# Rearranging the setup products over the PSUM banks of the second score buffer and renumbering their semaphore, in a raw GroupNorm + attention kernel

A Trainium2 kernel in raw Bass, reviewed for correctness before it was run.

## The reference

~~~python
import numpy as np
import jax
import jax.numpy as jnp
def _softmax(x, axis=-1):
    return jax.nn.softmax(x, axis=axis)
def _gelu(x):
    return jax.nn.gelu(x, approximate=True)
def _silu(x):
    return jax.nn.silu(x)
def _sigmoid(x):
    return jax.nn.sigmoid(x)
def _layernorm(x, axis=-1, eps=1e-05):
    m = jnp.mean(x, axis=axis, keepdims=True)
    v = jnp.var(x, axis=axis, keepdims=True)
    return (x - m) / jnp.sqrt(v + eps)
def _scatter_add(tgt, idx, src, axis=0):
    return tgt.at[idx].add(src)
def _segment_sum(src, seg, n):
    return jax.ops.segment_sum(src, seg, n)
kernel_name = 'mk_conv_seq_d1_conv_nchw256_r2_398f8d'
def setup_inputs(seed: int=0):
    np.random.seed(seed)
    _w = jnp.asarray
    def _rec_inputs():
        import jax
        import jax.numpy as jnp
        _gk = jax.random.key(seed)
        x = -0.0002928 + 1 * jax.random.normal(jax.random.fold_in(_gk, 1), (4, 128, 32, 32), jnp.float32)
        return x
    x = _rec_inputs()
    def _L0_conv_setup():
        import jax, jax.numpy as jnp
        import numpy as np
        EPS = 1e-05
        N_GROUPS = 4
        key = jax.random.key(seed)
        ks = jax.random.split(key, 4)
        B, C, H, W = (4, 128, 32, 32)
        x = jax.random.normal(ks[0], (B, C, H, W), dtype=jnp.float32)
        gn_gamma = jnp.ones((C,), dtype=jnp.float32)
        gn_beta = jnp.zeros((C,), dtype=jnp.float32)
        w_qkv = jax.random.normal(ks[1], (3 * C, C), dtype=jnp.float32) / np.sqrt(C)
        b_qkv = jnp.zeros((3 * C,), dtype=jnp.float32)
        w_out = jax.random.normal(ks[2], (C, C), dtype=jnp.float32) / np.sqrt(C)
        b_out = jnp.zeros((C,), dtype=jnp.float32)
        return {'x': x, 'gn_gamma': gn_gamma, 'gn_beta': gn_beta, 'w_qkv': w_qkv, 'b_qkv': b_qkv, 'w_out': w_out, 'b_out': b_out}
    _L0_conv_all = _L0_conv_setup()
    _L0_conv_in = {k: v for k, v in _L0_conv_all.items() if k in ('gn_gamma', 'gn_beta', 'w_qkv', 'b_qkv', 'w_out', 'b_out')}
    del _L0_conv_all
    return {'x': x, 'L0_conv_gn_gamma': _L0_conv_in['gn_gamma'], 'L0_conv_gn_beta': _L0_conv_in['gn_beta'], 'L0_conv_w_qkv': _L0_conv_in['w_qkv'], 'L0_conv_b_qkv': _L0_conv_in['b_qkv'], 'L0_conv_w_out': _L0_conv_in['w_out'], 'L0_conv_b_out': _L0_conv_in['b_out']}
def reference(x, L0_conv_gn_gamma, L0_conv_gn_beta, L0_conv_w_qkv, L0_conv_b_qkv, L0_conv_w_out, L0_conv_b_out):
    import jax
    import jax.numpy as jnp
    def _L0_conv_ref(x, gn_gamma, gn_beta, w_qkv, b_qkv, w_out, b_out):
        import jax, jax.numpy as jnp
        import numpy as np
        EPS = 1e-05
        N_GROUPS = 4
        B, C, H, W = x.shape
        N = H * W
        xg = x.reshape(B, N_GROUPS, C // N_GROUPS, H, W)
        mu = xg.mean(axis=(2, 3, 4), keepdims=True)
        var = xg.var(axis=(2, 3, 4), keepdims=True)
        y = ((xg - mu) * jax.lax.rsqrt(var + EPS)).reshape(B, C, H, W)
        y = y * gn_gamma[None, :, None, None] + gn_beta[None, :, None, None]
        qkv = jnp.einsum('bchw,dc->bdhw', y, w_qkv) + b_qkv[None, :, None, None]
        q, k, v = jnp.split(qkv, 3, axis=1)
        q = q.reshape(B, C, N).transpose(0, 2, 1)
        k = k.reshape(B, C, N)
        v = v.reshape(B, C, N).transpose(0, 2, 1)
        scores = jnp.einsum('bnc,bcm->bnm', q, k) * C ** (-0.5)
        w = jax.nn.softmax(scores, axis=-1)
        a = jnp.einsum('bnm,bmc->bnc', w, v)
        a = a.transpose(0, 2, 1).reshape(B, C, H, W)
        out = jnp.einsum('bchw,dc->bdhw', a, w_out) + b_out[None, :, None, None]
        return x + out
    def _gn(v, G=32, eps=1e-05):
        B_, C_, H_, W_ = v.shape
        g = v.reshape(B_, G, C_ // G, H_, W_)
        m = jnp.mean(g, axis=(2, 3, 4), keepdims=True)
        s = jnp.var(g, axis=(2, 3, 4), keepdims=True)
        return ((g - m) / jnp.sqrt(s + eps)).reshape(v.shape)
    def _ln_c(v, eps=1e-06):
        m = jnp.mean(v, axis=1, keepdims=True)
        s = jnp.var(v, axis=1, keepdims=True)
        return (v - m) / jnp.sqrt(s + eps)
    def _ln_t(v, eps=1e-05):
        m = jnp.mean(v, axis=-1, keepdims=True)
        s = jnp.var(v, axis=-1, keepdims=True)
        return (v - m) / jnp.sqrt(s + eps)
    def _to_tokens(v):
        B_, C_, H_, W_ = v.shape
        return v.reshape(B_, C_, H_ * W_).transpose(0, 2, 1)
    def _from_tokens(t, like):
        B_, C_, H_, W_ = like.shape
        return t.transpose(0, 2, 1).reshape(B_, C_, H_, W_)
    x = _L0_conv_ref(x, L0_conv_gn_gamma, L0_conv_gn_beta, L0_conv_w_qkv, L0_conv_b_qkv, L0_conv_w_out, L0_conv_b_out)
    return x
_drawn_inputs = setup_inputs
def setup_inputs(seed=0):
    import zlib
    import numpy as np
    out = dict(_drawn_inputs(seed))
    spreads = {'L0_conv_gn_gamma': (1.0, 0.2),
     'L0_conv_gn_beta': (0.0, 0.1),
     'L0_conv_b_qkv': (0.0, 0.1),
     'L0_conv_b_out': (0.0, 0.1)}
    factors = {}
    for name, (base, spread) in spreads.items():
        noise = np.random.default_rng([zlib.crc32(name.encode()), seed]).standard_normal(out[name].shape)
        drawn = base * np.exp(spread * noise) if base else spread * noise
        out[name] = jnp.asarray(drawn.astype(out[name].dtype))
    for name, factor in factors.items():
        out[name] = (out[name] * factor).astype(out[name].dtype)
    return out
~~~

## The kernel before

This version failed with a data race:

~~~text
PsumBankConflict: PSUM bank conflict (core 0): Activation READ(scores) and the earlier PE WRITE(scores) both use PSUM bank 2, partitions 0-31, and nothing orders them: the earlier instruction is PE instruction #40 and engine Activation is only synchronized with PE instructions through #36. Two engines may not access one 2048-byte PSUM bank within the same 32-partition quadrant at the same time, reads included and whether or not their bytes overlap (here partitions 0-127 on PE and 0-127 on Activation): the bank is one single-ported RAM per partition and the hardware does not arbitrate. On trn2 the NEFF runs to completion and NRT reports TRAINIUM_NC_ERROR_TYPE_PSUM_COLLISION (NRT_EXEC_COMPLETED_WITH_ERR, code 1004), a colliding read can return corrupted data and a colliding Activation or DVE write is mostly dropped; measured for every pairing of a PE write, an Activation read or write and a DVE read or write in one block, clean across quadrants and across banks. Order the two with a semaphore wait, or put them on different banks. (neuron-cc's scheduler fences such pairs, in a pass concourse does not run; Tile serializes the accesses to each PSUM bank.)
Prior Instruction I-1046 :  PE Matmult wait:S[bias_product_ready]>=1 out=[dt.float32@scores_set+1411:[[2048, 128], [1, 1]]] in=[dt.float32@bias_product_set:[[1, 128], [1, 1]], dt.float32@ones_set:[[128, 128], [1, 128]]] start_tensor_calc=True stop_tensor_calc=True tile_size=(128, 128) tile_position=(0, 0)  update:S[folds_done]++1
[cut]
~~~

~~~python
import concourse.bass as bass
from concourse import mybir
from contextlib import ExitStack
def attention_kernel(nc, x, vectors, weights, out):
    fp32 = mybir.dt.float32
    fp32r = mybir.dt.float32r
    ALU = mybir.AluOpType
    ACT = mybir.ActivationFunctionType
    AX = mybir.AxisListType
    BATCHES, C, H, W = x.shape
    N = H * W
    GROUPS = 4
    CG = C // GROUPS
    EPS = 1e-5
    SCALE = float(C) ** -0.5
    HALF = 512
    HALVES = N // HALF
    BLOCKS = N // 128
    QB = HALF // 128
    KT = N // 128
    RING = 4
    FIRST = 128
    SPLIT = 640
    JOBS = 5
    Z0, V0, V1, Z1, V2 = range(JOBS)
    JOB_SLOT = {4: Z0, 5: V0, 6: V1, 7: Z1}
    V_TILES = {V0: (0, 3), V1: (3, 6), V2: (6, 8)}
    V_NO = {V0: 0, V1: 1, V2: 2}
    VW = C + 2
    x_v = x.rearrange("b c h w -> b c (h w)")
    out_v = out.rearrange("b c h w -> b c (h w)")
    ctx = ExitStack()
    with ctx:
        def sb(name, shape, dt=fp32):
            return ctx.enter_context(nc.sbuf_tensor(name, shape, dt))
        def ps(name, shape):
            return ctx.enter_context(nc.psum_tensor(name, shape, fp32))
        def sem(name):
            return ctx.enter_context(nc.semaphore(name))
        xs = sb("xs", [C, BATCHES, N])
        vecs = sb("vecs", [C, 6])
        GAMMA, BETA, BQ, BK, BV, BOUT = (vecs[:, i:i + 1] for i in range(6))
        ws = sb("ws", [128, 4, C])
        WQ_T, WK_T, WV, WOUT_T = (ws[:, i, :] for i in range(4))
        blank = sb("blank", [128, 256], fp32r)
        ident = sb("ident", [128, 128])
        ones = sb("ones", [128, 128])
        group_mean = sb("group_mean", [128, 128])
        minus_mean = sb("minus_mean", [128, 128])
        minus_half = sb("minus_half", [128, BATCHES])
        centring = sb("centring", [128, 128])
        wqk = sb("wqk", [128, 2, C])
        fold_hi, fold_lo = sb("fold_hi", [C, C], fp32r), sb("fold_lo", [C, C], fp32r)
        wv_out = sb("wv_out", [C, VW])
        bias_product = sb("bias_product", [C, 1])
        z_bias = sb("z_bias", [C, 1])
        bias_score = sb("bias_score", [128, 1])
        out_bias = sb("out_bias", [C, 1])
        stats = sb("stats", [C, BATCHES * HALVES, 6])
        mean_var = sb("mean_var", [C, BATCHES, 2])
        spread = sb("spread", [C, BATCHES])
        var_eps = sb("var_eps", [C, BATCHES])
        rstd = sb("rstd", [C, BATCHES])
        norm_a = sb("norm_a", [C, BATCHES])
        norm_b = sb("norm_b", [C, BATCHES])
        y = sb("y", [C, 2, N])
        y_hi, y_lo = sb("y_hi", [C, 2, N], fp32r), sb("y_lo", [C, 2, N], fp32r)
        z_hi, z_lo = sb("z_hi", [C, 2, N], fp32r), sb("z_lo", [C, 2, N], fp32r)
        v_hi, v_lo = sb("v_hi", [128, 2, KT, C], fp32r), sb("v_lo", [128, 2, KT, C], fp32r)
        key_bias = sb("key_bias", [128, 2, BLOCKS])
        neg_max = sb("neg_max", [128, BLOCKS])
        shift = sb("shift", [128, BLOCKS])
        row_sum = sb("row_sum", [128, BLOCKS])
        inv_sum = sb("inv_sum", [128, BLOCKS])
        probs = sb("probs", [128, RING, N])
        pt_hi = sb("pt_hi", [128, 2, KT, HALF], fp32r)
        pt_lo = sb("pt_lo", [128, 2, KT, HALF], fp32r)
        result = sb("result", [C, 2, HALF])
        scores = ps("scores", [128, 2, N])
        turned = ps("turned", [128, 2, HALF])
        mixed = ps("mixed", [C, HALF])
        projected = ps("projected", [128, HALF])
        DEV, MINUS_MEAN, VARIANCE = 0, 8, 16
        setup = scores[:, 1, :]
        SET_W, SET_V, SET_OUT, SET_Z, SET_U, SET_S, SET_G = 0, 256, 384, 385, 386, 387, 512
        s_x = [[sem(f"x_loaded_{b}_{h}") for h in range(HALVES if b < 2 else 1)] for b in range(BATCHES)]
        s_w = sem("weights_loaded")
        s_vecs = sem("vectors_loaded")
        s_blank = sem("blank_made")
        s_const = sem("constants_made")
        s_step = sem("dve_step")
        s_means = sem("channel_means_ready")
        s_gmean = sem("group_means_ready")
        s_spread = sem("channel_spreads_ready")
        s_gvar = sem("group_variances_ready")
        s_var_eps = sem("variance_eps_ready")
        s_rstd = sem("rstd_ready")
        s_norm = sem("norm_ready")
        s_bias_product = sem("bias_product_ready")
        s_w_turned = sem("weights_turned")
        s_wqk = sem("turned_weights_copied")
        s_folded = sem("folds_done")
        s_fold_hi = sem("fold_head_ready")
        s_fold_lo = sem("fold_tail_ready")
        s_setup = sem("setup_vectors_ready")
        s_y0 = sem("first_y_pieces_ready")
        s_y0_rest = sem("first_y_last_piece_ready")
        s_y0_hi = sem("first_y_head_pieces_ready")
        s_y0_lo = sem("first_y_tail_pieces_ready")
        s_y0_lo_rest = sem("first_y_tail_last_piece_ready")
        s_z0 = sem("first_z_pieces_projected")
        s_z0_hi = sem("first_z_head_pieces_ready")
        s_z0_lo = sem("first_z_tail_pieces_ready")
        s_v0 = sem("first_v_projected")
        s_v0_hi = sem("first_v_head_ready")
        s_v0_lo = sem("first_v_tail_ready")
        s_y = sem("y_ready")
        s_y_hi = sem("y_head_ready")
        s_y_lo = sem("y_tail_ready")
        s_pj = sem("projected_ready")
        s_pj_hi = sem("projection_head_ready")
        s_pj_lo = sem("projection_tail_ready")
        s_key_bias = sem("key_bias_ready")
        s_scores = sem("scores_ready")
        s_max = sem("max_ready")
        s_shift = sem("shift_ready")
        s_exp = sem("exp_ready")
        s_inv = sem("inv_sum_ready")
        s_probs = sem("probs_normalised")
        s_turned = sem("probs_turned")
        s_pt_hi = sem("turned_head_ready")
        s_pt_lo = sem("turned_tail_ready")
        s_mixed = sem("mixed_chunk_done")
        s_result = sem("result_ready")
        s_stored = [sem("stored_even"), sem("stored_odd")]
        block_ctx = ctx.enter_context(nc.Block())
        def after(b, i, k):
            return (b, i + k) if i + k < BLOCKS else (b + 1, i + k - BLOCKS)
        def job_count(b, job):
            return JOBS * (b - 1) + job + 1
        def pt_count(b, i, j):
            return 2 * (BLOCKS * b + i) + j + 1
        @block_ctx.sync
        def _(sp):
            sp.dma_start(xs[:, 0, 0:HALF], x_v[0, :, 0:HALF]).then_inc(s_x[0][0], 16)
            sp.dma_start(ws[:, :, :], weights.rearrange("p (t c) -> p t c", t=4)).then_inc(s_w, 16)
            for h in range(HALVES):
                half = slice(h * HALF, (h + 1) * HALF)
                sp.dma_start(xs[:, 1, half], x_v[1, :, half]).then_inc(s_x[1][h], 16)
            for b in range(2, BATCHES):
                sp.dma_start(xs[:, b, :], x_v[b]).then_inc(s_x[b][0], 16)
            for b in range(BATCHES):
                for g in range(HALVES):
                    sp.wait_ge(s_result, HALVES * b + g + 1)
                    sp.dma_start(out_v[b, :, g * HALF:(g + 1) * HALF], result[:, g, :]).then_inc(s_stored[g], 16)
            for g in range(HALVES):
                sp.wait_ge(s_stored[g], 16 * BATCHES)
        @block_ctx.gpsimd
        def _(pool):
            pool.memset(ident[:, :], 0.0).then_inc(s_const, 1)
            pool.memset(group_mean[:, :], 0.0).then_inc(s_const, 1)
            pool.memset(minus_half[:, :], -0.5).then_inc(s_const, 1)
            pool.memset(ones[:, :], 1.0).then_inc(s_const, 1)
            pool.wait_ge(s_const, 4)
            pool.affine_select(out=ident[:, :], in_=ident[:, :], compare_op=ALU.not_equal, fill=1.0,
                               base=0, pattern=[[-1, 128]], channel_multiplier=1).then_inc(s_const, 1)
            for g in range(GROUPS):
                pool.wait_ge(s_const, 5 + g)
                pool.memset(group_mean[g * CG:(g + 1) * CG, g * CG:(g + 1) * CG], 1.0 / CG).then_inc(s_const, 1)
            pool.wait_ge(s_const, 5 + GROUPS)
            pool.tensor_tensor(centring[:, :], ident[:, :], group_mean[:, :], ALU.subtract).then_inc(s_const, 1)
            pool.tensor_scalar(minus_mean[:, :], group_mean[:, :], -1.0, None, ALU.mult).then_inc(s_const, 1)
            def rstd_of(lo, hi, n):
                pool.wait_ge(s_var_eps, n)
                pool.tensor_tensor(rstd[:, lo:hi], var_eps[:, lo:hi], minus_half[:, lo:hi],
                                   ALU.pow).then_inc(s_rstd, 1)
            def y_tail(b, h):
                half = slice(h * HALF, (h + 1) * HALF)
                pool.wait_ge(s_y, b)
                pool.wait_ge(s_y_hi, b)
                pool.tensor_tensor(y_lo[:, b % 2, half], y[:, b % 2, half], y_hi[:, b % 2, half].bitcast(fp32),
                                   ALU.subtract).then_inc(s_y_lo, 1)
            def normalise(b, i):
                pool.wait_ge(s_inv, BLOCKS * b + i + 1)
                pool.tensor_scalar(probs[:, i % RING, :], probs[:, i % RING, :], inv_sum[:, i:i + 1], 1.0,
                                   ALU.mult, ALU.mult).then_inc(s_probs, 1)
            pool.wait_ge(s_vecs, 16)
            pool.tensor_tensor(bias_product[:, :], BQ, BK, ALU.mult).then_inc(s_bias_product, 1)
            rstd_of(0, 1, 1)
            rest = slice(SPLIT, N)
            pool.wait_ge(s_norm, 1)
            pool.tensor_scalar(y[:, 0, rest], xs[:, 0, rest], norm_a[:, 0:1], norm_b[:, 0:1],
                               ALU.mult, ALU.add).then_inc(s_y0_rest, 1)
            pool.wait_ge(s_y0_rest, 1)
            pool.wait_ge(s_y0_hi, 3)
            pool.tensor_tensor(y_lo[:, 0, rest], y[:, 0, rest], y_hi[:, 0, rest].bitcast(fp32),
                               ALU.subtract).then_inc(s_y0_lo_rest, 1)
            normalise(0, 0)
            normalise(0, 1)
            for b in range(BATCHES):
                for i in range(BLOCKS):
                    behind = 0 < b < BATCHES - 1 and i == 3
                    if behind:
                        y_tail(b + 1, 0)
                    if after(b, i, 2)[0] < BATCHES:
                        normalise(*after(b, i, 2))
                    if behind:
                        y_tail(b + 1, 1)
                    if b == 0 and i == 1:
                        rstd_of(1, 2, 2)
                    if b == 1 and i == 1:
                        rstd_of(2, BATCHES, 3)
                    if b == 0 and i == 2:
                        pool.wait_ge(s_norm, 2)
                        pool.tensor_scalar(y[:, 1, :], xs[:, 1, :], norm_a[:, 1:2], norm_b[:, 1:2],
                                           ALU.mult, ALU.add).then_inc(s_y, 1)
                    if b == 0 and i == 3:
                        y_tail(1, 0)
                        y_tail(1, 1)
        @block_ctx.scalar
        def _(act):
            act.dma_start(xs[:, 0, HALF:N], x_v[0, :, HALF:N]).then_inc(s_x[0][1], 16)
            act.dma_start(vecs[:, :], vectors).then_inc(s_vecs, 16)
            def y_head(b):
                act.wait_ge(s_y, b)
                act.activation(y_hi[:, b % 2, :], y[:, b % 2, :], ACT.Copy).then_inc(s_y_hi, 1)
            def projection_head(b, job):
                act.wait_ge(s_pj, job_count(b, job))
                if job in V_TILES:
                    lo, hi = V_TILES[job]
                    act.activation(v_hi[:, b % 2, lo:hi, :],
                                   projected[:, 0:(hi - lo) * VW].rearrange("p (t c) -> p t c", c=VW)[:, :, 0:C],
                                   ACT.Copy).then_inc(s_pj_hi, 1)
                else:
                    half = slice(0, HALF) if job == Z0 else slice(HALF, N)
                    act.activation(z_hi[:, b % 2, half], projected[:, :], ACT.Identity,
                                   bias=z_bias[:, :]).then_inc(s_pj_hi, 1)
            def exponentials(b, i):
                act.wait_ge(s_shift, BLOCKS * b + i + 1)
                if BLOCKS * b + i >= RING:
                    act.wait_ge(s_turned, 2 * (BLOCKS * b + i - RING + 1))
                act.activation(probs[:, i % RING, :], scores[:, i % 2, :], ACT.Exp,
                               bias=shift[:, i:i + 1], accum_out=row_sum[:, i:i + 1]).then_inc(s_exp, 1)
            def turned_heads(b, i):
                g = i // QB
                if i % QB == 0 and HALVES * b + g >= 2:
                    act.wait_ge(s_mixed, QB * (HALVES * b + g - 1))
                for j in range(2):
                    act.wait_ge(s_turned, pt_count(b, i, j))
                    act.activation(pt_hi[:, g, j * 4:(j + 1) * 4, i % QB * 128:(i % QB + 1) * 128],
                                   turned[:, j, :].rearrange("p (k n) -> p k n", n=128),
                                   ACT.Copy).then_inc(s_pt_hi, 1)
            act.wait_ge(s_w_turned, 1)
            act.activation(wqk[:, :, :], setup[:, SET_W:SET_W + 2 * C].rearrange("p (t c) -> p t c", c=C),
                           ACT.Copy).then_inc(s_wqk, 1)
            act.wait_ge(s_folded, 1)
            act.activation(fold_hi[:, :], setup[:, SET_G:SET_G + C], ACT.Copy, scale=SCALE).then_inc(s_fold_hi, 1)
            act.wait_ge(s_norm, 1)
            for piece in (slice(0, FIRST), slice(FIRST, SPLIT)):
                act.activation(y_hi[:, 0, piece], xs[:, 0, piece], ACT.Identity, scale=norm_a[:, 0:1],
                               bias=norm_b[:, 0:1]).then_inc(s_y0_hi, 1)
            act.wait_ge(s_folded, 2)
            act.activation(z_bias[:, :], setup[:, SET_Z:SET_Z + 1], ACT.Copy, scale=SCALE).then_inc(s_setup, 1)
            act.wait_ge(s_z0, 1)
            act.wait_ge(s_setup, 1)
            act.activation(z_hi[:, 0, 0:FIRST], projected[:, 0:FIRST], ACT.Identity,
                           bias=z_bias[:, :]).then_inc(s_z0_hi, 1)
            act.activation(y_hi[:, 0, SPLIT:N], xs[:, 0, SPLIT:N], ACT.Identity, scale=norm_a[:, 0:1],
                           bias=norm_b[:, 0:1]).then_inc(s_y0_hi, 1)
            act.wait_ge(s_z0, 2)
            act.activation(z_hi[:, 0, FIRST:HALF], turned[:, 0, FIRST:HALF], ACT.Identity,
                           bias=z_bias[:, :]).then_inc(s_z0_hi, 1)
            def first_value_heads(job, bank):
                lo, hi = V_TILES[job]
                act.wait_ge(s_v0, V_NO[job] + 1)
                act.activation(v_hi[:, 0, lo:hi, :],
                               bank[:, 0:(hi - lo) * VW].rearrange("p (t c) -> p t c", c=VW)[:, :, 0:C],
                               ACT.Copy).then_inc(s_v0_hi, 1)
            act.wait_ge(s_folded, 3)
            act.activation(wv_out[:, 0:C], setup[:, SET_V:SET_V + C], ACT.Copy).then_inc(s_setup, 1)
            act.activation(wv_out[:, C:C + 1], setup[:, SET_U:SET_U + 1], ACT.Copy, scale=SCALE).then_inc(s_setup, 1)
            act.activation(bias_score[:, :], setup[:, SET_S:SET_S + 1], ACT.Copy, scale=SCALE).then_inc(s_setup, 1)
            act.activation(out_bias[:, :], setup[:, SET_OUT:SET_OUT + 1], ACT.Identity, bias=BOUT).then_inc(s_setup, 1)
            first_value_heads(V0, turned[:, 1, :])
            exponentials(0, 0)
            act.wait_ge(s_z0, 3)
            act.activation(z_hi[:, 0, HALF:N], mixed[:, :], ACT.Identity, bias=z_bias[:, :]).then_inc(s_z0_hi, 1)
            exponentials(0, 1)
            first_value_heads(V1, projected)
            for b in range(BATCHES):
                last = b + 1 == BATCHES
                for i in range(BLOCKS):
                    turned_heads(b, i)
                    if i == 0 and b > 0:
                        projection_head(b, V2)
                    if i == 0 and b == 0:
                        first_value_heads(V2, projected)
                    if i in JOB_SLOT and not last:
                        projection_head(b + 1, JOB_SLOT[i])
                    if after(b, i, 2)[0] < BATCHES:
                        exponentials(*after(b, i, 2))
                    if i == 2 and not last:
                        y_head(b + 1)
        @block_ctx.vector
        def _(dve):
            steps_done = [0]
            def step(ins):
                steps_done[0] += 1
                ins.then_inc(s_step, 1)
            def half_stats(b, h):
                dve.wait_ge(s_x[b][h if b < 2 else 0], 16)
                step(dve.bn_stats(stats[:, b * HALVES + h, :], xs[:, b, h * HALF:(h + 1) * HALF]))
            def channel_stats(lo, hi):
                dve.wait_ge(s_step, steps_done[0])
                for b in range(lo, hi):
                    dve.bn_aggr(mean_var[:, b, :], stats[:, b * HALVES:(b + 1) * HALVES, :]
                                .rearrange("p a k -> p (a k)")).then_inc(s_means, 1)
            def channel_spreads(lo, hi, matmuls, sums):
                dve.wait_ge(s_gmean, matmuls)
                dve.wait_ge(s_means, hi)
                for b in range(lo, hi):
                    deviation = sums[:, DEV + b:DEV + b + 1]
                    dve.scalar_tensor_tensor(out=spread[:, b:b + 1], in0=deviation, scalar=deviation,
                                             in1=mean_var[:, b, 1:2], op0=ALU.mult, op1=ALU.add).then_inc(s_spread, 1)
            def variances(lo, hi, n, sums):
                dve.wait_ge(s_gvar, n)
                dve.tensor_scalar(var_eps[:, lo:hi], sums[:, VARIANCE + lo:VARIANCE + hi], EPS, None,
                                  ALU.add).then_inc(s_var_eps, 1)
            def coefficients(lo, hi, n, minus_means):
                dve.wait_ge(s_rstd, n)
                dve.wait_ge(s_gmean, 2 * n)
                step(dve.tensor_scalar(norm_a[:, lo:hi], rstd[:, lo:hi], GAMMA, None, ALU.mult))
                dve.wait_ge(s_step, steps_done[0])
                for b in range(lo, hi):
                    dve.scalar_tensor_tensor(out=norm_b[:, b:b + 1],
                                             in0=minus_means[:, MINUS_MEAN + b:MINUS_MEAN + b + 1],
                                             scalar=norm_a[:, b:b + 1], in1=BETA, op0=ALU.mult,
                                             op1=ALU.add).then_inc(s_norm, 1)
            def normalised(b):
                dve.wait_ge(s_norm, b + 1)
                if b >= 2:
                    dve.wait_ge(s_pj, job_count(b - 1, Z0))
                dve.tensor_scalar(y[:, b % 2, :], xs[:, b, :], norm_a[:, b:b + 1], norm_b[:, b:b + 1],
                                  ALU.mult, ALU.add).then_inc(s_y, 1)
            def value_tiles(job, bank):
                lo, hi = V_TILES[job]
                return bank[:, 0:(hi - lo) * VW].rearrange("p (t c) -> p t c", c=VW)
            def key_biases(b, job, bank):
                lo, hi = V_TILES[job]
                dve.tensor_scalar(key_bias[:, b % 2, lo:hi], value_tiles(job, bank)[:, :, C], bias_score[:, :], None,
                                  ALU.add).then_inc(s_key_bias, 1)
            def value_tails(b, job, bank, s_lo):
                lo, hi = V_TILES[job]
                dve.tensor_tensor(v_lo[:, b % 2, lo:hi, :], value_tiles(job, bank)[:, :, 0:C],
                                  v_hi[:, b % 2, lo:hi, :].bitcast(fp32), ALU.subtract).then_inc(s_lo, 1)
            def projection_tail(b, job):
                dve.wait_ge(s_pj_hi, job_count(b, job))
                if job in V_TILES:
                    key_biases(b, job, projected)
                    value_tails(b, job, projected, s_pj_lo)
                else:
                    half = slice(0, HALF) if job == Z0 else slice(HALF, N)
                    dve.scalar_tensor_tensor(out=z_lo[:, b % 2, half], in0=projected[:, :], scalar=z_bias[:, :],
                                             in1=z_hi[:, b % 2, half].bitcast(fp32), op0=ALU.add,
                                             op1=ALU.subtract).then_inc(s_pj_lo, 1)
            def first_z_tail(n, bank, lo, hi):
                dve.wait_ge(s_z0_hi, n)
                dve.scalar_tensor_tensor(out=z_lo[:, 0, lo:hi], in0=bank, scalar=z_bias[:, :],
                                         in1=z_hi[:, 0, lo:hi].bitcast(fp32), op0=ALU.add,
                                         op1=ALU.subtract).then_inc(s_z0_lo, 1)
            def maximum(b, i):
                n = BLOCKS * b + i
                dve.wait_ge(s_scores, n + 1)
                dve.tensor_reduce(neg_max[:, i:i + 1], scores[:, i % 2, :], AX.X, ALU.max,
                                  negate=True).then_inc(s_max, 1)
                bias = key_bias[:, b % 2, i:i + 1]
                if n == 0:
                    dve.wait_ge(s_setup, 5)
                    first_key_biases(V0, turned[:, 1, :])
                dve.wait_ge(s_key_bias, 3 * b + min(i // 3, 2) + 1)
                dve.wait_ge(s_max, n + 1)
                dve.tensor_scalar(shift[:, i:i + 1], neg_max[:, i:i + 1], bias, bias, ALU.subtract,
                                  ALU.add).then_inc(s_shift, 1)
            def inverse_sum(b, i):
                dve.wait_ge(s_exp, BLOCKS * b + i + 1)
                dve.reciprocal(inv_sum[:, i:i + 1], row_sum[:, i:i + 1]).then_inc(s_inv, 1)
            def turned_tails(b, i):
                g = i // QB
                for j in range(2):
                    dve.wait_ge(s_pt_hi, pt_count(b, i, j))
                    to = (slice(None), g, slice(j * 4, (j + 1) * 4), slice(i % QB * 128, (i % QB + 1) * 128))
                    dve.tensor_tensor(pt_lo[to], turned[:, j, :].rearrange("p (k n) -> p k n", n=128),
                                      pt_hi[to].bitcast(fp32), ALU.subtract).then_inc(s_pt_lo, 1)
            def results(b, g, bank):
                dve.wait_ge(s_mixed, QB * (HALVES * b + g + 1))
                if b >= 1:
                    dve.wait_ge(s_stored[g], 16 * b)
                dve.scalar_tensor_tensor(out=result[:, g, :], in0=bank[:, :], scalar=out_bias[:, :],
                                         in1=xs[:, b, g * HALF:(g + 1) * HALF], op0=ALU.add,
                                         op1=ALU.add).then_inc(s_result, 1)
            dve.memset(blank[:, :].bitcast(fp32), 0.0).then_inc(s_blank, 1)
            half_stats(0, 0)
            half_stats(0, 1)
            channel_stats(0, 1)
            channel_spreads(0, 1, 1, projected)
            variances(0, 1, 1, projected)
            dve.wait_ge(s_fold_hi, 1)
            dve.scalar_tensor_tensor(out=fold_lo[:, :], in0=setup[:, SET_G:SET_G + C], scalar=SCALE,
                                     in1=fold_hi[:, :].bitcast(fp32), op0=ALU.mult,
                                     op1=ALU.subtract).then_inc(s_fold_lo, 1)
            dve.wait_ge(s_vecs, 16)
            coefficients(0, 1, 1, mixed)
            dve.wait_ge(s_norm, 1)
            pieces = (slice(0, FIRST), slice(FIRST, SPLIT))
            dve.tensor_scalar(y[:, 0, pieces[0]], xs[:, 0, pieces[0]], norm_a[:, 0:1], norm_b[:, 0:1],
                              ALU.mult, ALU.add).then_inc(s_y0, 1)
            dve.wait_ge(s_y0, 1)
            dve.wait_ge(s_y0_hi, 1)
            dve.tensor_tensor(y_lo[:, 0, pieces[0]], y[:, 0, pieces[0]], y_hi[:, 0, pieces[0]].bitcast(fp32),
                              ALU.subtract).then_inc(s_y0_lo, 1)
            dve.tensor_scalar(y[:, 0, pieces[1]], xs[:, 0, pieces[1]], norm_a[:, 0:1], norm_b[:, 0:1],
                              ALU.mult, ALU.add).then_inc(s_y0, 1)
            dve.wait_ge(s_y0, 2)
            dve.wait_ge(s_y0_hi, 2)
            dve.tensor_tensor(y_lo[:, 0, pieces[1]], y[:, 0, pieces[1]], y_hi[:, 0, pieces[1]].bitcast(fp32),
                              ALU.subtract).then_inc(s_y0_lo, 1)
            dve.wait_ge(s_setup, 1)
            first_z_tail(1, projected[:, 0:FIRST], 0, FIRST)
            half_stats(1, 0)
            first_z_tail(2, turned[:, 0, FIRST:HALF], FIRST, HALF)
            def first_value_tails(job, bank):
                dve.wait_ge(s_v0_hi, V_NO[job] + 1)
                value_tails(0, job, bank, s_v0_lo)
            def first_key_biases(job, bank):
                dve.wait_ge(s_v0_hi, V_NO[job] + 1)
                key_biases(0, job, bank)
            maximum(0, 0)
            maximum(0, 1)
            inverse_sum(0, 0)
            first_value_tails(V0, turned[:, 1, :])
            half_stats(1, 1)
            inverse_sum(0, 1)
            first_z_tail(3, mixed[:, :], HALF, N)
            first_key_biases(V1, projected)
            first_value_tails(V1, projected)
            channel_stats(1, 2)
            for b in range(BATCHES):
                last = b + 1 == BATCHES
                for i in range(BLOCKS):
                    ahead = after(b, i, 2)
                    if ahead[0] < BATCHES:
                        maximum(*ahead)
                    turned_tails(b, i)
                    if i == 0 and b > 0:
                        projection_tail(b, V2)
                    if b == 0 and i == 0:
                        first_key_biases(V2, projected)
                        first_value_tails(V2, projected)
                        channel_spreads(1, 2, 3, mixed)
                    if b == 0 and i == 1:
                        variances(1, 2, 2, mixed)
                    if b == 1 and i == 1:
                        channel_spreads(2, BATCHES, 5, projected)
                    if i in JOB_SLOT and not last:
                        projection_tail(b + 1, JOB_SLOT[i])
                    if i == 7:
                        results(b, 0, mixed)
                    if i == 3 and b > 0:
                        results(b - 1, 1, mixed)
                    if ahead[0] < BATCHES:
                        inverse_sum(*ahead)
                    if b == 0 and i == 2:
                        coefficients(1, 2, 2, mixed)
                    if b == 0 and i >= QB:
                        half_stats(2 + (i - QB) // 2, i % 2)
                        if i == 7:
                            channel_stats(2, BATCHES)
                    if b == 1 and i == 1:
                        variances(2, BATCHES, 3, projected)
                        coefficients(2, BATCHES, 3, projected)
                    if 0 < b and i == 1 and not last:
                        normalised(b + 1)
            results(BATCHES - 1, 1, projected)
        @block_ctx.tensor
        def _(pe):
            def group_means(lo, hi, sums, minus_means):
                pe.wait_ge(s_means, hi)
                pe.matmul(sums[:, DEV + lo:DEV + hi], centring[:, :], mean_var[:, lo:hi, 0],
                          start=True, stop=True).then_inc(s_gmean, 1)
                pe.matmul(minus_means[:, MINUS_MEAN + lo:MINUS_MEAN + hi], minus_mean[:, :],
                          mean_var[:, lo:hi, 0], start=True, stop=True).then_inc(s_gmean, 1)
            def group_variances(lo, hi, sums):
                pe.wait_ge(s_spread, hi)
                pe.matmul(sums[:, VARIANCE + lo:VARIANCE + hi], group_mean[:, :], spread[:, lo:hi],
                          start=True, stop=True).then_inc(s_gvar, 1)
            def values(b, job, bank):
                lo, hi = V_TILES[job]
                for t in range(lo, hi):
                    mm = pe.matmul(bank[:, (t - lo) * VW:(t - lo) * VW + C + 1], y[:, b % 2, t * 128:(t + 1) * 128],
                                   wv_out[:, 0:C + 1], start=True, stop=True)
                return mm
            def projection(b, job):
                if b == 2 and job == Z0:
                    pe.wait_ge(s_norm, BATCHES)
                if job_count(b, job) > 1:
                    pe.wait_ge(s_pj_lo, job_count(b, job) - 1)
                if job in V_TILES:
                    pe.wait_ge(s_y, b)
                    if b == 1 and job == V0:
                        pe.wait_ge(s_v0_lo, 3)
                    mm = values(b, job, projected)
                else:
                    half = slice(0, HALF) if job == Z0 else slice(HALF, N)
                    pe.wait_ge(s_y_lo, HALVES * (b - 1) + (1 if job == Z0 else 2))
                    pe.wait_ge(s_y_hi, b)
                    if b == 1:
                        pe.wait_ge(s_v0_lo, 3)
                    pe.matmul(projected[:, :], fold_hi[:, :], y_hi[:, b % 2, half], start=True, stop=False)
                    pe.matmul(projected[:, :], fold_hi[:, :], y_lo[:, b % 2, half], start=False, stop=False)
                    mm = pe.matmul(projected[:, :], fold_lo[:, :], y_hi[:, b % 2, half], start=False, stop=True)
                mm.then_inc(s_pj, 1)
            halves = [slice(h * HALF, (h + 1) * HALF) for h in range(HALVES)]
            def block_scores(b, i):
                n = BLOCKS * b + i
                if b > 0 and i == 0:
                    pe.wait_ge(s_pj_lo, job_count(b, Z0))
                    pe.wait_ge(s_y_lo, HALVES * b)
                if b > 0 and i == QB:
                    pe.wait_ge(s_pj_lo, job_count(b, Z1))
                if b == 0 and i == QB:
                    pe.wait_ge(s_z0_lo, 3)
                if n >= 2:
                    pe.wait_ge(s_exp, n - 1)
                query = slice(i * 128, (i + 1) * 128)
                to = [scores[:, i % 2, half] for half in halves]
                for h in range(HALVES):
                    pe.matmul(to[h], z_hi[:, b % 2, query], y_hi[:, b % 2, halves[h]], start=True, stop=False)
                    pe.matmul(to[h], z_hi[:, b % 2, query], y_lo[:, b % 2, halves[h]], start=False, stop=False)
                for h in range(HALVES):
                    mm = pe.matmul(to[h], z_lo[:, b % 2, query], y_hi[:, b % 2, halves[h]], start=False, stop=True)
                mm.then_inc(s_scores, 1)
            def turn(b, i):
                pe.wait_ge(s_probs, BLOCKS * b + i + 1)
                for j in range(2):
                    if BLOCKS * b + i > 0:
                        pe.wait_ge(s_pt_lo, pt_count(b, i, j) - 2)
                    for k in range(4):
                        key = (j * 4 + k) * 128
                        mm = pe.transpose(turned[:, j, k * 128:(k + 1) * 128],
                                          probs[:, i % RING, key:key + 128], ident[:, :])
                    mm.then_inc(s_turned, 1)
            def mix(b, g, chunk, bank):
                group = HALVES * b + g
                if chunk == 0 and bank is mixed:
                    if group > 0:
                        pe.wait_ge(s_result, group)
                    else:
                        pe.wait_ge(s_norm, 2)
                        pe.wait_ge(s_z0_lo, 3)
                if chunk % 2 == 0:
                    pe.wait_ge(s_pt_lo, pt_count(b, QB * g + QB - 1, chunk // 2))
                if chunk == 0 and g == 0:
                    if b > 0:
                        pe.wait_ge(s_pj_lo, job_count(b, V2))
                    else:
                        pe.wait_ge(s_v0_lo, 3)
                for k in range(2 * chunk, 2 * chunk + 2):
                    v = (slice(None), b % 2, k, slice(None))
                    pe.matmul(bank[:, :], v_hi[v], pt_hi[:, g, k, :], start=(k == 0), stop=False)
                    pe.matmul(bank[:, :], v_hi[v], pt_lo[:, g, k, :], start=False, stop=False)
                    mm = pe.matmul(bank[:, :], v_lo[v], pt_hi[:, g, k, :], start=False, stop=(k == KT - 1))
                mm.then_inc(s_mixed, 1)
            def keep_warm(count):
                for _ in range(count):
                    pe.matmul(scores[:, 0, 0:128], ident[:, :], ident[:, :], start=True, stop=True)
            pe.wait_ge(s_blank, 1)
            for k in range(16):
                rows = slice(k % 4 * 32, k % 4 * 32 + 32)
                pe.matmul(scores[:, k % 4 // 2, k % 2 * HALF:k % 2 * HALF + 128], blank[rows, 0:128],
                          blank[rows, 0:128], start=True, stop=True)
            for k in range(10):
                pe.matmul(scores[:, 0, 0:256], blank[:, 0:128], blank[:, :], start=True, stop=True)
            pe.wait_ge(s_const, 7 + GROUPS)
            keep_warm(3)
            pe.wait_ge(s_w, 16)
            pe.transpose(setup[:, SET_W:SET_W + C], WQ_T, ident[:, :])
            pe.transpose(setup[:, SET_W + C:SET_W + 2 * C], WK_T, ident[:, :]).then_inc(s_w_turned, 1)
            group_means(0, 1, projected, mixed)
            group_variances(0, 1, projected)
            pe.wait_ge(s_wqk, 1)
            pe.matmul(setup[:, SET_G:SET_G + C], wqk[:, 0, :], wqk[:, 1, :], start=True, stop=True).then_inc(s_folded, 1)
            pe.wait_ge(s_vecs, 16)
            pe.matmul(setup[:, SET_Z:SET_Z + 1], wqk[:, 1, :], BQ, start=True, stop=True).then_inc(s_folded, 1)
            pe.matmul(setup[:, SET_U:SET_U + 1], wqk[:, 0, :], BK, start=True, stop=True)
            pe.matmul(setup[:, SET_V:SET_V + C], WV, WOUT_T, start=True, stop=True)
            pe.matmul(setup[:, SET_OUT:SET_OUT + 1], WOUT_T, BV, start=True, stop=True)
            pe.wait_ge(s_bias_product, 1)
            pe.matmul(setup[:, SET_S:SET_S + 1], ones[:, :], bias_product[:, :], start=True, stop=True).then_inc(s_folded, 1)
            keep_warm(2)
            first = slice(0, FIRST)
            left = slice(FIRST, HALF)
            pe.wait_ge(s_norm, 1)
            pe.wait_ge(s_fold_hi, 1)
            pe.wait_ge(s_fold_lo, 1)
            pe.wait_ge(s_y0_hi, 1)
            pe.matmul(projected[:, first], fold_hi[:, :], y_hi[:, 0, first], start=True, stop=False)
            pe.matmul(projected[:, first], fold_lo[:, :], y_hi[:, 0, first], start=False, stop=False)
            pe.wait_ge(s_y0_lo, 1)
            pe.matmul(projected[:, first], fold_hi[:, :], y_lo[:, 0, first], start=False, stop=True).then_inc(s_z0, 1)
            pe.wait_ge(s_y0_hi, 2)
            pe.matmul(turned[:, 0, left], fold_hi[:, :], y_hi[:, 0, left], start=True, stop=False)
            pe.matmul(turned[:, 0, left], fold_lo[:, :], y_hi[:, 0, left], start=False, stop=False)
            to = [scores[:, 0, half] for half in halves]
            pe.wait_ge(s_z0_hi, 1)
            pe.matmul(to[0], z_hi[:, 0, first], y_hi[:, 0, halves[0]], start=True, stop=False)
            pe.wait_ge(s_y0_lo, 2)
            pe.matmul(turned[:, 0, left], fold_hi[:, :], y_lo[:, 0, left], start=False, stop=True).then_inc(s_z0, 1)
            pe.matmul(to[0], z_hi[:, 0, first], y_lo[:, 0, halves[0]], start=False, stop=False)
            pe.wait_ge(s_y0_hi, 3)
            pe.matmul(to[1], z_hi[:, 0, first], y_hi[:, 0, halves[1]], start=True, stop=False)
            pe.wait_ge(s_z0_lo, 1)
            pe.matmul(to[0], z_lo[:, 0, first], y_hi[:, 0, halves[0]], start=False, stop=True)
            pe.matmul(to[1], z_lo[:, 0, first], y_hi[:, 0, halves[1]], start=False, stop=False)
            pe.wait_ge(s_y0_lo_rest, 1)
            pe.matmul(to[1], z_hi[:, 0, first], y_lo[:, 0, halves[1]], start=False, stop=True).then_inc(s_scores, 1)
            pe.wait_ge(s_setup, 5)
            values(0, V0, turned[:, 1, :]).then_inc(s_v0, 1)
            pe.wait_ge(s_z0_lo, 2)
            block_scores(0, 1)
            pe.matmul(mixed[:, :], fold_hi[:, :], y_hi[:, 0, halves[1]], start=True, stop=False)
            pe.matmul(mixed[:, :], fold_hi[:, :], y_lo[:, 0, halves[1]], start=False, stop=False)
            pe.matmul(mixed[:, :], fold_lo[:, :], y_hi[:, 0, halves[1]], start=False, stop=True).then_inc(s_z0, 1)
            pe.wait_ge(s_y0_rest, 1)
            values(0, V1, projected).then_inc(s_v0, 1)
            for b in range(BATCHES):
                last = b + 1 == BATCHES
                for i in range(BLOCKS):
                    ahead = after(b, i, 2)
                    if ahead[0] < BATCHES:
                        block_scores(*ahead)
                    if b == 0 and i == 0:
                        pe.wait_ge(s_v0_lo, 1)
                    turn(b, i)
                    if b == 0 and i == 0:
                        pe.wait_ge(s_v0_lo, 2)
                        values(0, V2, projected).then_inc(s_v0, 1)
                    if b == 0 and i == 0:
                        pe.wait_ge(s_z0_lo, 3)
                        group_means(1, 2, mixed, mixed)
                    if b == 0 and i == 1:
                        group_variances(1, 2, mixed)
                    if i == 0 and b > 0:
                        projection(b, V2)
                    if i in JOB_SLOT and not last:
                        projection(b + 1, JOB_SLOT[i])
                    if i >= QB:
                        mix(b, 0, i - QB, mixed)
                    elif b > 0:
                        mix(b - 1, 1, i, mixed)
                    if b == 1 and i == 0:
                        pe.wait_ge(s_pj_lo, job_count(1, V2))
                        group_means(2, BATCHES, projected, projected)
                    if b == 1 and i == 1:
                        group_variances(2, BATCHES, projected)
            for chunk in range(QB):
                mix(BATCHES - 1, 1, chunk, projected)
_N = 'L0_conv_'
def kernel(**inputs):
    import numpy as _np
    import concourse.bacc as _bacc
    from concourse import mybir as _mybir
    from concourse.bass_utils import run_bass_kernel_spmd as _run
    x = _np.ascontiguousarray(inputs['x'])
    c = x.shape[1]
    wq, wk, wv = _np.asarray(inputs[_N + 'w_qkv']).reshape(3, c, c)
    bq, bk, bv = _np.asarray(inputs[_N + 'b_qkv']).reshape(3, c)
    vectors = _np.ascontiguousarray(_np.stack(
        [inputs[_N + 'gn_gamma'], inputs[_N + 'gn_beta'], bq, bk, bv, inputs[_N + 'b_out']], axis=1))
    weights = _np.ascontiguousarray(_np.concatenate(
        [wq.T, wk.T, wv, _np.asarray(inputs[_N + 'w_out']).T], axis=1))
    nc = _bacc.Bacc("TRN2", target_bir_lowering=False, num_devices=1)
    arrays, args = {}, []
    for name, a in (("x", x), ("vectors", vectors), ("weights", weights)):
        arrays[f"in_{name}_dram"] = a
        args.append(nc.dram_tensor(f"in_{name}_dram", a.shape, _mybir.dt.from_np(a.dtype), kind="ExternalInput").ap())
    args.append(nc.dram_tensor("out_0_dram", x.shape, _mybir.dt.float32, kind="ExternalOutput").ap())
    attention_kernel(nc, *args)
    r = _run(nc, [arrays], core_ids=[0])
    return r.results[0]["out_0_dram"]
~~~

## The change

The kernel borrows `scores[:, 1, :]` during start-up as scratch for the folded weights and bias vectors. The change moves the z-bias product `SET_Z` next to the folded weight `SET_G`, so the Activation reads needed first use one PSUM bank while TensorE goes on filling the other. `s_folded` now counts two groups, G with Z and then U, V, OUT and S. Activation's waits are lowered to match.

~~~diff
--- before.py
+++ after.py
@@ -81,9 +81,9 @@
         mixed = ps("mixed", [C, HALF])
         projected = ps("projected", [128, HALF])
         DEV, MINUS_MEAN, VARIANCE = 0, 8, 16
         setup = scores[:, 1, :]
-        SET_W, SET_V, SET_OUT, SET_Z, SET_U, SET_S, SET_G = 0, 256, 384, 385, 386, 387, 512
+        SET_W, SET_V, SET_OUT, SET_U, SET_S, SET_G, SET_Z = 0, 256, 384, 385, 386, 512, 640
         s_x = [[sem(f"x_loaded_{b}_{h}") for h in range(HALVES if b < 2 else 1)] for b in range(BATCHES)]
         s_w = sem("weights_loaded")
         s_vecs = sem("vectors_loaded")
         s_blank = sem("blank_made")
@@ -258,9 +258,9 @@
             act.wait_ge(s_norm, 1)
             for piece in (slice(0, FIRST), slice(FIRST, SPLIT)):
                 act.activation(y_hi[:, 0, piece], xs[:, 0, piece], ACT.Identity, scale=norm_a[:, 0:1],
                                bias=norm_b[:, 0:1]).then_inc(s_y0_hi, 1)
-            act.wait_ge(s_folded, 2)
+            act.wait_ge(s_folded, 1)
             act.activation(z_bias[:, :], setup[:, SET_Z:SET_Z + 1], ACT.Copy, scale=SCALE).then_inc(s_setup, 1)
             act.wait_ge(s_z0, 1)
             act.wait_ge(s_setup, 1)
             act.activation(z_hi[:, 0, 0:FIRST], projected[:, 0:FIRST], ACT.Identity,
@@ -275,9 +275,9 @@
                 act.wait_ge(s_v0, V_NO[job] + 1)
                 act.activation(v_hi[:, 0, lo:hi, :],
                                bank[:, 0:(hi - lo) * VW].rearrange("p (t c) -> p t c", c=VW)[:, :, 0:C],
                                ACT.Copy).then_inc(s_v0_hi, 1)
-            act.wait_ge(s_folded, 3)
+            act.wait_ge(s_folded, 2)
             act.activation(wv_out[:, 0:C], setup[:, SET_V:SET_V + C], ACT.Copy).then_inc(s_setup, 1)
             act.activation(wv_out[:, C:C + 1], setup[:, SET_U:SET_U + 1], ACT.Copy, scale=SCALE).then_inc(s_setup, 1)
             act.activation(bias_score[:, :], setup[:, SET_S:SET_S + 1], ACT.Copy, scale=SCALE).then_inc(s_setup, 1)
             act.activation(out_bias[:, :], setup[:, SET_OUT:SET_OUT + 1], ACT.Identity, bias=BOUT).then_inc(s_setup, 1)
@@ -587,9 +587,9 @@
             pe.transpose(setup[:, SET_W + C:SET_W + 2 * C], WK_T, ident[:, :]).then_inc(s_w_turned, 1)
             group_means(0, 1, projected, mixed)
             group_variances(0, 1, projected)
             pe.wait_ge(s_wqk, 1)
-            pe.matmul(setup[:, SET_G:SET_G + C], wqk[:, 0, :], wqk[:, 1, :], start=True, stop=True).then_inc(s_folded, 1)
+            pe.matmul(setup[:, SET_G:SET_G + C], wqk[:, 0, :], wqk[:, 1, :], start=True, stop=True)
             pe.wait_ge(s_vecs, 16)
             pe.matmul(setup[:, SET_Z:SET_Z + 1], wqk[:, 1, :], BQ, start=True, stop=True).then_inc(s_folded, 1)
             pe.matmul(setup[:, SET_U:SET_U + 1], wqk[:, 0, :], BK, start=True, stop=True)
             pe.matmul(setup[:, SET_V:SET_V + C], WV, WOUT_T, start=True, stop=True)
~~~

## The check

The check is the build for the chip, then a run in the instruction-level simulator with its race detector on. The run must end, and the outputs must be finite and agree with the reference within bounds. The ways it can end:

A. it passes
B. a data race: two accesses to the same memory (SBUF, PSUM or DRAM) that nothing orders, a PSUM bank conflict among them
C. a semaphore race: a wait that different increments can meet, or an increment or clear that is not ordered with a wait and can change what the wait sees
D. deadlock or hang: instructions wait on each other for ever, whether the build finds the cycle, the simulator stops, or the run times out
E. NaN or inf turns up in an output or on the way
F. wrong values: finite, but they differ from the reference by more than the check allows
G. a read of memory that was never written or still holds another tile's data, or an access out of bounds
H. the build refuses the kernel: no space, an operand or instruction that the hardware rules do not allow, or a check of the builder such as low-precision accumulation
I. the chip stops the program with an error

## The review, before the run

**Bank map.** `scores` is four 2 KiB banks, 0–3. `turned` is 4 and 5, `mixed` is 6 and `projected` is 7. `setup` is banks 2 and 3, split at column 512.

**The edited area.** W (0–255), V (256–383), OUT 384, U 385 and S 386 are in bank 2. G (512–639) and Z (640) are in bank 3, with no overlap.

- `s_folded` is incremented by Z and by S, so it ends at 2. The waits are 1, 1 and 2. PE completes in order, so Z's increment also covers G.
- Activation reads G and Z in bank 3 while PE writes only other banks. The reported conflict is closed.
- There is a new pairing in bank 3: DVE's `fold_lo` read against Activation's `z_bias` read. `fold_lo` waits on `s_fold_hi`. `z_bias` follows `act.wait_ge(s_norm, 1)`, which DVE increments after `fold_lo`. Ordered.
- V, U, S and OUT are read after `s_folded` 2. PE returns to banks 2 and 3 in `block_scores(0, 1)`, after `s_fold_lo` 1 and `s_setup` 5. Safe.
- `start=True` on Z clears bits in bank 3 but leaves G's data. Nothing accumulates there.
- G's group now waits for `s_vecs`, a DMA issued at the start. No cycle.

**Start-up after that point.**

- `projected[:, first]` and `turned[:, 0, left]` are read by Activation and then DVE, chained by `s_z0_hi` and `s_z0_lo`.
- PE reuses bank 7 after `s_z0_lo` 2, bank 5 after `s_v0_lo` 1 and bank 6 after `s_z0_lo` 3.
- Score buffer 0 is rewritten after `s_exp` 1. Activation and DVE work on opposite halves of `turned`.

**Batch 1 statistics: the least trusted place.** PE at b=0, i=0 runs `group_means(1, 2, mixed, mixed)`. The first matmul writes `mixed[:, 1:2]` and takes `s_gmean` to 3. The second writes `mixed[:, 9:10]` and takes it to 4. Both are in bank 6, partitions 0–127, with no wait between them.

DVE runs `channel_spreads(1, 2, 3, mixed)`, which does `dve.wait_ge(s_gmean, 3)` and reads `mixed[:, 1:2]`. That wait covers the first matmul and not the second.

DVE's other PE knowledge at this point is older:
- `s_scores` 3 comes from `block_scores(0, 2)`.
- `s_pt_hi` 2 comes through `s_turned` 2.
- `s_v0_hi` 3 comes through `s_v0` 3, the V2 values matmul issued just before `group_means`.
- `s_means` is DVE's own semaphore.

None reaches the MINUS_MEAN matmul. In the other direction, that matmul waits for nothing DVE does after `channel_stats(1, 2)`.

Disjoint columns do not help. The Trainium skill's PSUM page says a PE write and a VectorE read collide per bank and 32-partition quadrant, whatever the bytes.

The old report shows the detector credits only the increment a wait asks for. Activation waited for `s_folded` 2 and was credited through #36, although #40 had already run. The pattern here is the same: two writes to one bank, with a wait on the first.

The sibling calls escape:
- `channel_spreads(0, 1, 1, projected)` has its second matmul in `mixed`, a different bank.
- `channel_spreads(2, BATCHES, 5, projected)` runs at b=1, i=1, after `maximum(1, 3)` waited for scores that PE issued after both matmuls.

The earlier run stopped before reaching this point, so its report says nothing about it. Waiting for 4 at the batch 1 call would close it.

**Other checks.**

- Algebra: G = WqᵀWk, Z = Wkᵀbq, V = WvᵀWoutᵀ and OUT = Wout·bv are right. The per-query bias cancels in the softmax.
- `s_const` reaches 11 = 7 + GROUPS. `s_setup` reaches 5.
- Later `mixed` users are ordered: `group_variances(1, 2, mixed)` waits `s_spread` 2, and `mix(0, 0, 0, mixed)` waits `s_norm` 2.
- No unwritten read or shape fault was found.

Chances: A 9%, B 84%, C 1%, D 2%, E 1%, F 1%, G 1%, H 1%, I 0%.

Forecast: B

## The result

The version failed with a data race.

~~~text
PsumBankConflict: PSUM bank conflict (core 0): DVE READ(mixed) and the earlier PE WRITE(mixed) both use PSUM bank 6, partitions 0-31, and nothing orders them: the earlier instruction is PE instruction #87 and engine DVE is only synchronized with PE instructions through #86. Two engines may not access one 2048-byte PSUM bank within the same 32-partition quadrant at the same time, reads included and whether or not their bytes overlap (here partitions 0-127 on PE and 0-127 on DVE): the bank is one single-ported RAM per partition and the hardware does not arbitrate. On trn2 the NEFF runs to completion and NRT reports TRAINIUM_NC_ERROR_TYPE_PSUM_COLLISION (NRT_EXEC_COMPLETED_WITH_ERR, code 1004), a colliding read can return corrupted data and a colliding Activation or DVE write is mostly dropped; measured for every pairing of a PE write, an Activation read or write and a DVE read or write in one block, clean across quadrants and across banks. Order the two with a semaphore wait, or put them on different banks. (neuron-cc's scheduler fences such pairs, in a pass concourse does not run; Tile serializes the accesses to each PSUM bank.)
Prior Instruction I-1113 :  PE Matmult out=[dt.float32@mixed_set+9:[[512, 128], [1, 1]]] in=[dt.float32@mean_var_set+2:[[8, 128], [2, 1]], dt.float32@minus_mean_set:[[128, 128], [1, 128]]] start_tensor_calc=True stop_tensor_calc=True tile_size=(128, 128) tile_position=(0, 0)  update:S[group_means_ready]++1
Current Instruction I-570 : DVE TensorScalarPtr wait:S[channel_means_ready]>=2 out=[dt.float32@spread_set+1:[[4, 128], [1, 1]]] in=[dt.float32@mixed_set+1:[[512, 128], [1, 1]], dt.float32@mixed_set+1:[[512, 128], [1, 1]], dt.float32@mean_var_set+3:[[8, 128], [1, 1]]] op0=AluOpType.mult reverse0=False op1=AluOpType.add reverse1=False apply_transpose=False is_tensor_scalar_addr=False is_scalar_tensor_tensor=True is_tensor_tensor_scan=False negate_second_output=False  update:S[channel_spreads_ready]++1
~~~

## The repair

A later version passed the same check. Against the failing version:

~~~diff
--- before.py
+++ after.py
@@ -456,11 +456,11 @@
                     if b == 0 and i == 0:
                         first_key_biases(V2, projected)
                         first_value_tails(V2, projected)
-                        channel_spreads(1, 2, 3, mixed)
+                        channel_spreads(1, 2, 4, mixed)
                     if b == 0 and i == 1:
                         variances(1, 2, 2, mixed)
                     if b == 1 and i == 1:
-                        channel_spreads(2, BATCHES, 5, projected)
+                        channel_spreads(2, BATCHES, 6, projected)
                     if i in JOB_SLOT and not last:
                         projection_tail(b + 1, JOB_SLOT[i])
                     if i == 7:
~~~

## Which parts matter

Each of these was run through the same check:

- only the part of the repair at lines 459 to 459 (from `channel_spreads(1, 2, 3, mixed)`) of the failing version: passed the check
- only the part of the repair at lines 463 to 463 (from `channel_spreads(2, BATCHES, 5, projected)`) of the failing version: failed with a data race, as before

## Why

The fault is on two lines that the change did not touch. On TensorE, in the trip b=0, i=0, `group_means(1, 2, mixed, mixed)` issues two matmuls into one PSUM bank. The first writes `sums[:, DEV + lo:DEV + hi]`, which is `mixed[:, 1:2]`. The second writes `minus_means[:, MINUS_MEAN + lo:MINUS_MEAN + hi]`, which is `mixed[:, 9:10]`. Each adds 1 to `s_gmean`. The batch 0 call left it at 2, so these take it to 3 and then 4, and nothing on TensorE waits between them.

On VectorE, `channel_spreads(1, 2, 3, mixed)` waits for 3 and then reads `mixed[:, 1:2]`. The value 3 shows that the first matmul is done and says nothing of the second.

The numbers in the message can be counted out, matmuls and transposes from 1:

- The 40 up to the `SET_S` product are the 40 of the earlier report.
- `keep_warm(2)` ends at 42, the first z and score products at 54, and `values(0, V0, ...)` at 57.
- `block_scores(0, 1)` ends at 63, the third z product at 66, and V1 at 69.
- In the trip b=0, i=0, `block_scores(0, 2)` ends at 75, `turn` at 83, and V2 at 85.
- The two group means are therefore #86 and #87.

VectorE is synchronized through #86, the matmul that its wait names, and the conflicting write is #87. The operands agree: `mixed_set+9` is `MINUS_MEAN` + 1, and `mixed_set+1` is `DEV` + 1. The wait printed on the reading instruction, `S[channel_means_ready]>=2`, is on VectorE's own semaphore and adds nothing about TensorE.

The columns differ, but the conflict goes by bank and quadrant, as the message states.

The edited lines have no part in this. The pair reported before, Activation against PE #40 in bank 2, is not the pair reported now. The same `group_means` and `channel_spreads` calls stood in the version before, behind that earlier failure.

The repair's line 459, `channel_spreads(1, 2, 4, mixed)`, removes the fault, and it passed the check alone. It cures rather than silences: 4 is reached only when the second matmul completes, so both writes precede the read. The next TensorE write to `mixed` is `group_variances(1, 2, mixed)`, which waits for `s_spread` 2, and the reading instruction gives that increment. The new wait closes no cycle, because the second matmul waits for nothing from VectorE beyond what the first already needed.

Line 463, which changes 5 to 6, failed alone with the same race and was not needed beside line 459. In code order, TensorE issues `group_means(2, BATCHES, projected, projected)` at b=1, i=0, before `block_scores(1, 3)` at b=1, i=1. VectorE runs `maximum(1, 3)` at the start of b=1, i=1, and that waits for `s_scores` 12, which comes from `block_scores(1, 3)`. Both matmuls are already ordered there, so line 463 only states the order directly.

The evidence does not show whether the two accesses overlapped in simulated time, only that nothing ordered them.

## On a chip

It can do harm on a chip: the Trainium skill's PSUM page says a TensorE write and a VectorE read in one bank and quadrant at the same time raise `PSUM_COLLISION` (status 1004), and the read may return wrong data, which here would enter batch 1's variance. That needs a real overlap between the short second matmul and the read, and no chip run is shown that settles whether it occurs.

## The review in hindsight

The review forecast B and named the cause, the engine pair and the bank. The deciding step was to split `group_means` into its two increments and set each against the wait: "That wait covers the first matmul and not the second." It then listed what else VectorE knew of TensorE at that point (`s_scores` 3, `s_pt_hi` 2, `s_v0_hi` 3) and found that each falls before the second matmul. The latest of these is the V2 product, #85 in the count, and the message's limit of #86 fits.

It also took from the earlier report how the detector gives credit, through the increment a wait asks for. Its clearance of the call with 5 held: the repair of line 459 passed without line 463. Its proposed fix, "Waiting for 4 at the batch 1 call would close it", is the part that passed alone. No real flaw shows in the steps that led to the forecast.

## What to carry to other kernels

When a producer issues several matmuls into one PSUM bank with no wait between them and each bumps the same semaphore, check that the reader is ordered after the last of them, even if it needs only the first result's columns. Check each call separately: here the same helper was safe where its two outputs lay in different banks, and where the reader's earlier wait, on a product issued after both, already covered them. After a reported bank conflict is repaired, walk through the rest of the kernel for the same pattern, since here a second pair lay behind the one reported first.
